# A change to a kernel

A Trainium2 kernel in raw Bass. Each change is traced through the code before it is run; then its result is given, and at the end why.

## The inputs

From the reference program:

~~~python
kernel_name = 'mk_seq_postln_d2_jaxref_r8_9c2f17'
~~~

The reference program's inputs, by name, type and shape:

~~~text
L0_attn_hidden_states: float32 [4, 512, 256]
L0_attn_Wq: float32 [2048, 256]
L0_attn_bq: float32 [2048]
L0_attn_Wk: float32 [512, 256]
L0_attn_bk: float32 [512]
L0_attn_Wv: float32 [512, 256]
L0_attn_bv: float32 [512]
L0_attn_Wo: float32 [256, 2048]
L0_ffn_select_weight: float32 [8, 256, 8]
L0_ffn_select_mean_diff: float32 [8, 256]
L0_ffn_imp_center: float32 [8]
L0_ffn_imp_slope: float32 [8]
L0_ffn_lora_update: float32 [8, 256, 8]
L0_ffn_lora_degen: float32 [8, 256, 8]
L0_ffn_bias_w: float32 [8, 256]
L0_ffn_debias_w: float32 [8, 256]
L1_attn_Wq: float32 [256, 256]
L1_attn_Wk: float32 [256, 256]
L1_attn_Wv: float32 [256, 256]
L1_attn_Wo: float32 [256, 256]
L1_attn_bo: float32 [256]
L1_ffn_G: float32 [256, 8]
L1_ffn_gate_w: float32 [8, 32, 256]
L1_ffn_up_w: float32 [8, 32, 256]
L1_ffn_down_w: float32 [8, 256, 32]
L1_ffn_lora_A: float32 [8, 16, 256]
L1_ffn_lora_B: float32 [8, 256, 16]
~~~

## The kernel

This version passes the check below. Parts that the changes do not touch are left out, as marked.

~~~python
from contextlib import ExitStack
import concourse.bass as bass
from concourse import mybir
F32 = mybir.dt.float32
F32R = mybir.dt.float32r
ALU = mybir.AluOpType
ACT = mybir.ActivationFunctionType
AX = mybir.AxisListType
P = 128
B, T, D = 4, 512, 256
KD = D // P
NT = T // P
# ... lines 13 to 27 left out
H1, DH1 = 16, 16
SCALE1 = DH1 ** -0.5
ROWS_S = 3 * DH1
HI_HI, LO_HI, HI_LO = slice(0, 2 * DH1, 2), slice(1, 2 * DH1, 2), slice(2 * DH1, 3 * DH1)
# ... lines 32 to 35 left out
SLOTS = 8
# ... lines 37 to 50 left out
def at_least(eng, sem, value):
    if not isinstance(value, int) or value > 0:
        eng.wait_ge(sem, value)
# ... lines 54 to 56 left out
    def __init__(self, eng, sem, each, b, n=0):
        self.eng, self.sem, self.base, self.n = eng, sem, each * b, n
# ... lines 59 to 77 left out
def layer0_attention(nc, a, kept, ctx):
    with ExitStack() as memory:
        def sb(name, shape, dt=F32):
            return memory.enter_context(nc.sbuf_tensor(name, [P] + shape, dt))
        def ps(name):
            return memory.enter_context(nc.psum_tensor(name, [P, 512], F32))
        def sem(name):
            return ctx.enter_context(nc.semaphore(name))
# ... lines 86 to 580 left out
                scale(b, 4)
                invert(b, 1)
                scaled_lo(b, 4)
                for n in range(5, H0):
                    scale(b, n)
                    if n % 2 == 1 and n > 5:
                        scaled_lo(b, n - 1)
                    if n == 5:
                        parts(b, 1)
                    if n in (6, 8, 10, 12):
                        map_lo(b, 4 + (n - 6) // 2)
                    if n in (9, 11) and more:
                        split_x(b + 1, (n - 9) // 2)
                    beside("project", n)
            dve.wait_ge(wk_in, 16)
            for k in range(KD):
                dve.tensor_copy(wkv_hi[:, k, 0:512], raw_k[:, k, :]).then_inc(wk_hi_ready, 1)
            for k in range(KD):
                split_x(0, k)
                split_keys(k)
            split_values()
            dve.wait_ge(kv_bias_in, 32)
            body(0, False, True)
            with dve.Fori(1, B - 1) as b:
                body(b, True, True)
            body(B - 1, True, False, beside)
            return residual, residual_stats, residual_merge
        first = First()
        first.sync, first.gpsimd, first.tensor, first.scalar, first.vector = sync, gpsimd, tensor, scalar, vector
        first.y_done, first.q_done, first.scaled, first.v_ready, first.sk_ready, first.zk_ready = y_done, q_done, scaled, v_ready, sk_ready, zk_ready
        first.kvT_done, first.sk_sum_step, first.xT_lo_ready, first.m_lo_ready = kvT_done, sk_sum_step, xT_lo_ready, m_lo_ready
        first.den_ready, first.res_ready, first.res_kept, first.stats_ready = den_ready, res_ready, res_kept, stats_ready
        return first
def by_tile(x):
    return x[:, :].rearrange("p (t o) -> p t o", o=1)
def over_last(x, n):
    return x.rearrange("p (a o) -> p a o", o=1).broadcast_to([x.shape[0], x.shape[1], n])
def over_tiles(x):
    return x.rearrange("p (o n) -> p o n", o=1).broadcast_to([P, NT, x.shape[1]])
def update_attention_experts(nc, a, kept, out, first):
    with ExitStack() as ctx:
        def sb(name, shape, dt=F32, parts=P):
            return ctx.enter_context(nc.sbuf_tensor(name, [parts] + shape, dt))
        def sem(name):
            return ctx.enter_context(nc.semaphore(name))
        xs, stats = kept.xs, kept.stats
        ident, ones, fw, md, slope, center, rank = kept.consts.values()
        fprod, fconst, down0, bo = kept.fprod, kept.fconst, kept.down0, kept.bo
        wqkv_hi, wqkv_lo = kept.wqkv_hi, kept.wqkv_lo
        wo = sb("wo1", [2, D])
        win_hi, win_lo = sb("win_hi", [KD, W1], F32R), sb("win_lo", [KD, W1], F32R)
        down1 = sb("down1", [3, D])
        half, ones_row, ones_row_ready = kept.half, kept.ones_row, sem("ones_row_ready")
        rstd1, xf, ssq, pr, gt, gmax, kmax, keep = kept.rstd1, kept.xf, kept.ssq, kept.pr, kept.gt, kept.gmax, kept.kmax, kept.keep
# ... lines 635 to 641 stand in the diff
        probs = kept.shared
        raw = probs[:, :, :].rearrange("p s n -> p (s n)")
        ctT, rsum, cx = sb("ctT", [T]), sb("rsum", [NT, 4]), sb("cx", [NT, D])
        xk = sb("xk", [2, NT, D])
        x3T_hi, x3T_lo = sb("x3T_hi", [KD, T], F32R), sb("x3T_lo", [KD, T], F32R)
        th, sg, uw = sb("th", [2, E1 * F1]), sb("sg", [E1 * F1]), sb("uw", [E1 * F1])
        hid = sb("hid", [NT, 3 * P])
        turned = sb("turned", [3, T])
        hidT = turned
        lgT = turned[0:E1, KD, :]
        pr2 = x1T[:, 0, 0:NT * E0 * S0].rearrange("p (t n) -> p t n", t=NT)
        rt = {n: sb(f"rt_{n}", [NT, E1]) for n in (
            "rel", "e", "sc", "eq1", "key1", "pick1", "less", "eq2", "key2", "pick2", "both", "w", "wh")}
        rm = {n: sb(f"rm_{n}", [NT]) for n in ("max", "sum", "rsum", "max1", "kmax1", "max2", "kmax2")}
        ln = {i: {"bn": sb(f"ln{i}_bn", [NT, 6]), "tmp": sb(f"ln{i}_tmp", [NT, 3]), "mean_neg": sb(f"ln{i}_mean_neg", [NT]), "shift": sb(f"ln{i}_shift", [NT]), "var": sb(f"ln{i}_var", [NT]),
                  "rstd": sb(f"ln{i}_rstd", [NT])} for i in (3, 4)}
        ln[2] = kept.ln2
        side = [ctx.enter_context(nc.psum_tensor(f"side{i}", [P, 512], F32)) for i in range(2)]
        side_k = [x[:, :].rearrange("p (k n) -> p k n", k=KD) for x in side]
        side_t = side_k
        bank_s = [ctx.enter_context(nc.psum_tensor(f"bank_s{i}", [P, 512], F32)) for i in range(2)]
        bank_st = [ctx.enter_context(nc.psum_tensor(f"bank_st{i}", [P, 512], F32)) for i in range(2)]
        bank_c = ctx.enter_context(nc.psum_tensor("bank_c", [P, 512], F32))
        bank_t = ctx.enter_context(nc.psum_tensor("bank_t", [P, 512], F32))
        banks = {0: side[0], 1: side[1], "n": bank_st[1], "t": bank_t}
        def selection(b, i):
            return "n" if b == 0 else i
        def update_home(b):
            return 0 if b < 2 else "t"
        def by_k(home):
            return banks[home][:, :].rearrange("p (k n) -> p k n", k=KD)
        def score_bank(b, u):
            return (bank_s + bank_st)[u % 4] if b == 0 and u < 4 * LEAD else bank_s[u % 2]
        last_banks = ((side[1], side[0]), (bank_s[0], bank_s[1]), (bank_st[0], bank_st[1]), (bank_c, bank_t))
        tile_banks = tuple(bank[:, 0:D] for bank in bank_s + bank_st)
        def half_tiles(i):
            return slice(2 * i, 2 * i + 2)
        def half_tokens(i):
# ... lines 680 to 686 stand in the diff
        pr_done, pr_ready, gate_step, zc_ready, ge_ready, gate_ready, hm_ready = (
            sem("pr_done"), sem("pr_ready"), sem("gate_step"), sem("zc_ready"), sem("ge_ready"), sem("gate_ready"), sem("hm_ready"))
        hmT_done, hmT_ready, up_done, r2_ready = sem("hmT_done"), sem("hmT_ready"), sem("up_done"), sem("r2_ready")
        bn_ready, merge_step, var_ready, rstd_ready, shift_ready, x_ready = (
            {i: sem(f"ln{i}_{n}_ready") for i in (2, 3, 4)} for n in ("bn", "merge", "var", "rstd", "shift", "x"))
        x2T_done, x2T_hi_ready, x2T_lo_ready, x2_kept = sem("x2T_done"), sem("x2T_hi_ready"), sem("x2T_lo_ready"), sem("x2_kept")
        qk_done, qk_hi_ready, qk_lo_ready = sem("qk_done"), sem("qk_hi_ready"), sem("qk_lo_ready")
        stack_in = [sem("stack_in0"), sem("stack_in1")]
        vp_done, v_ready = sem("vp_done"), sem("v1_ready")
        s_done, max_ready = sem("s_done"), sem("max_ready")
        nmax_hi_ready, nmax_lo_ready = sem("nmax_hi_ready"), sem("nmax_lo_ready")
        maxT_done, sh_ready, shift_in = sem("maxT_done"), sem("sh_ready"), sem("shift_in")
        st_done, p_ready, pv_done = sem("st_done"), sem("p_ready"), sem("pv_done")
        ct_ready, ctT_done, rsum_ready, cx_ready = sem("ct_ready"), sem("ctT_done"), sem("rsum_ready"), sem("cx_ready")
        wo_done, r3_ready = sem("wo_done"), sem("r3_ready")
        x3T_done, x3T_hi_ready, x3T_lo_ready = sem("x3T_done"), sem("x3T_hi_ready"), sem("x3T_lo_ready")
        up_in_done, gate_in_done = sem("up_in_done"), sem("gate_in_done")
        th_ready, uw_ready, sg_ready, hid_ready = sem("th_ready"), sem("uw_ready"), sem("sg_ready"), sem("hid_ready")
        lgT_done, lgT_ready, lg_done = sem("lgT_done"), sem("lgT_ready"), sem("lg_done")
        route_step, rel_ready, re_ready, w_ready = sem("route_step"), sem("rel_ready"), sem("re_ready"), sem("w_ready")
        hidT_done, hidT_ready, down_done, r4_ready = sem("hidT_done"), sem("hidT_ready"), sem("down_done"), sem("r4_ready")
        down1_in, stored = sem("down1_in"), [sem("stored0"), sem("stored1")]
        STACK_DMAS = 6
        def scores_beside(b, n, j):
            u = 4 * (n // 2 + LEAD) + j
            if u < 64:
                return [(b, u)]
            return [(b + 1, u - 64)] if b + 1 < B else []
        def expert_half(b):
            return 20 if b + 1 < B else 16
        block = ctx.enter_context(nc.Block())
        @block.sync
        def _(sp):
            first.sync(sp)
            def load_stack(b, i):
                half_, keys = divmod(i, 2)
                stack = ks if keys else qs
                base = ROW_TILE * half_
                hi_rows, lo_rows = ((HI_HI, LO_HI), HI_LO) if keys else ((HI_LO, HI_HI), LO_HI)
                def rows_out(src, rows_):
                    sp.dma_start(stack[base + rows_.start:base + rows_.stop:rows_.step, b % 2, :, :].bitcast(F32),
                                 src[:, i % 2, :].bitcast(F32)).then_inc(stack_in[half_], 16)
                at_least(sp, st_done, 64 * (b - 1))
                sp.wait_ge(qk_hi_ready, 4 * b + i + 1)
                for rows_ in hi_rows:
                    rows_out(qk_hi, rows_)
                sp.wait_ge(qk_lo_ready, 4 * b + i + 1)
                rows_out(qk_lo, lo_rows)
            def shift(b, g):
                sp.wait_ge(sh_ready, 4 * b + g + 1)
                heads = slice(4 * (g % 2), 4 * (g % 2) + 4)
                for i in range(2):
                    row = ROW_TILE * (g // 2) + ROWS_S + i
                    sp.dma_start(qs[row:row + 1, b % 2, heads, :].bitcast(F32), sh[4 * i:4 * i + 4, :].bitcast(F32)).then_inc(shift_in, 16)
# ... lines 741 to 758 left out
            def key_ones(parity):
                for half_ in range(2):
                    row = ROW_TILE * half_ + ROWS_S
                    sp.dma_start(ks[row:row + 2, parity, :, :].rearrange("p h (c m) -> p (h c) m", m=P).bitcast(F32),
                                 ones_row[:, :].rearrange("p (o m) -> p o m", o=1).broadcast_to([2, H1 // 2 * NT, P]).bitcast(F32)).then_inc(k_ones_in[parity], 16)
# ... lines 764 to 783 left out
        def _(pool):
            def rstd_x1(first_b, last_b):
                part = slice(NT * first_b, NT * last_b)
                pool.wait_ge(half_ready, 1)
                pool.wait_ge(first.stats_ready, last_b)
                pool.tensor_tensor(rstd1[:, part].rearrange("p (t o) -> p t o", o=1), stats[:, part, 1:2],
                                   half[:, part].rearrange("p (t o) -> p t o", o=1), ALU.pow).then_inc(rstd1_ready, last_b - first_b)
            def normalize_first():
                pool.wait_ge(rstd1_ready, 1)
                pool.wait_ge(first.res_kept, 1)
                for t in range(NT):
                    pool.tensor_scalar(xf[:, t, :], tile(xs, 0, t), tile(stats, 0, t)[:, 0:1], rstd1[:, t:t + 1], ALU.add, ALU.mult).then_inc(x1_ready, 1)
            def split_weights(i, n0, n1, hi, lo):
                pool.wait_ge(w_hi_ready, i + 1)
                pool.tensor_tensor(lo[:, :, :].rearrange("p k n -> p (k n)"), raw[:, n0:n1],
                                   hi[:, :, :].rearrange("p k n -> p (k n)").bitcast(F32), ALU.subtract).then_inc(w_lo_ready, 1)
            def rstd(i, b):
                pool.wait_ge(var_ready[i], b + 1)
                pool.tensor_tensor(ln[i]["rstd"][:, :], ln[i]["var"][:, :], half[:, 0:NT], ALU.pow).then_inc(rstd_ready[i], 1)
                pool.wait_ge(rstd_ready[i], b + 1)
                pool.tensor_tensor(ln[i]["shift"][:, :], ln[i]["mean_neg"][:, :], ln[i]["rstd"][:, :], ALU.mult).then_inc(shift_ready[i], 1)
            def hidden_update(b):
                pool.wait_ge(gate_ready, b + 1)
                for t in range(NT):
                    pool.tensor_tensor(hm[:, t, 0:E0 * R0].rearrange("p (n r) -> p n r", r=R0),
                                       pr[:, t, E0 * S0:E0 * (S0 + R0)].rearrange("p (n r) -> p n r", r=R0),
                                       over_last(hm[:, t, E0 * R0:U0], R0), ALU.mult).then_inc(hm_ready, 1)
            def keep_x2(b):
                pool.wait_ge(x2T_done, 2 * (b + 1))
                pool.wait_ge(kept.update_in, 32)
                pool.tensor_tensor(tiles(xs, b), xf[:, :, :], over_tiles(bo[:, :]), ALU.add).then_inc(x2_kept, 1)
            def body(b):
                if b + 1 < B:
                    rstd(2, b + 1)
                if b == 0:
                    rstd_x1(2, 3)
                if b > 0:
                    rstd(3, b - 1)
                if b + 1 < B:
                    keep_x2(b + 1)
                if b > 1:
                    rstd(4, b - 2)
                if b + 2 < B:
                    hidden_update(b + 2)
                if b == 0:
                    rstd_x1(3, 4)
                if b + 1 == B:
                    rstd(4, b - 1)
            def beside(stage, n):
                if stage == "setup":
                    pool.memset(half[:, :], -0.5).then_inc(half_ready, 1)
                if stage == "start":
                    rstd_x1(0, 2)
                    normalize_first()
                if stage == "keys summed":
                    hidden_update(0)
                    split_weights(0, 0, RAW_SPLIT, wqkv_hi, wqkv_lo)
                if stage == "scaled" and n == 7:
                    rstd(2, 0)
# ... lines 843 to 852 stand in the diff
            rstd(3, B - 1)
            rstd(4, B - 1)
        @block.tensor
        def _(pe):
            last_read = {}
            def take(bank):
                if bank in last_read:
                    pe.wait_ge(*last_read[bank])
            def turn(src, done, ready, b, i, home):
                pe.wait_ge(ready, NT * b + 2 * i + 2)
                take(home)
                for t in range(2):
                    for k in range(KD):
                        mm = pe.transpose(by_k(home)[:, k, t * P:(t + 1) * P], src[:, 2 * i + t, k * P:(k + 1) * P], ident[:, :])
                mm.then_inc(done, 1)
            def turn_x1(b, i):
                turn(xf, x1T_done, x1_ready, b, i, selection(b, i))
                last_read[selection(b, i)] = (x1T_ready, 2 * b + i + 1)
            def select(b, i):
                pe.wait_ge(x1T_ready, 2 * b + i + 1)
                take(selection(b, i))
                for t in range(2):
                    tok = (2 * i + t) * P
                    for k in range(KD):
                        mm = pe.matmul(by_k(selection(b, i))[:, t, 0:W0], x1T[:, k, tok:tok + P], fw[:, k, :], start=k == 0, stop=k == KD - 1)
                mm.then_inc(pr_done, 1)
                last_read[selection(b, i)] = (pr_ready, 2 * b + i + 1)
            def turn_hm(b):
                pe.wait_ge(hm_ready, NT * (b + 1))
                take(update_home(b))
                for t in range(NT):
                    mm = pe.transpose(banks[update_home(b)][0:U0, t * P:(t + 1) * P], hm[:, t, :], ident[:, :])
                mm.then_inc(hmT_done, 1)
                last_read[update_home(b)] = (hmT_ready, b + 1)
            def update(b, i):
                pe.wait_ge(hmT_ready, b + 1)
                take(i)
                for t in range(2):
                    tok = (2 * i + t) * P
                    mm = pe.matmul(side_t[i][:, t, :], hmT[:, tok:tok + P], down0[:, :], start=True, stop=True)
                mm.then_inc(up_done, 1)
                last_read[i] = (r2_ready, NT * b + 2 * i + 2)
            def turn_x2(b, i):
                turn(xf, x2T_done, x_ready[2], b, i, i)
                last_read[i] = (x2T_lo_ready, 2 * b + i + 1)
            def query_key(b, i):
                pe.wait_ge(w_lo_ready, 1)
                pe.wait_ge(x2T_lo_ready, 2 * (b + 1))
                take(i % 2)
                first = (i % 2) * D + (i // 2) * P
                cols = slice(first, first + P)
                n = 0
                for k in range(KD):
                    for lhs, rhs in split_passes(wqkv_hi[:, k, cols], wqkv_lo[:, k, cols], x2T_hi[:, k, :], x2T_lo[:, k, :]):
                        mm = pe.matmul(side[i % 2][:, :], lhs, rhs, start=n == 0, stop=n == 3 * KD - 1)
                        n += 1
                mm.then_inc(qk_done, 1)
                last_read[i % 2] = (qk_lo_ready, 4 * b + i + 1)
            def value(b, i):
                pe.wait_ge(x2T_lo_ready, 2 * (b + 1))
                take(i)
                for t in range(2):
                    tok = slice((2 * i + t) * P, (2 * i + t + 1) * P)
                    n = 0
                    for k in range(KD):
                        for lhs, rhs in split_passes(x2T_hi[:, k, tok], x2T_lo[:, k, tok], wqkv_hi[:, k, 2 * D:], wqkv_lo[:, k, 2 * D:]):
                            mm = pe.matmul(side_t[i][:, t, :], lhs, rhs, start=n == 0, stop=n == 3 * KD - 1)
                            n += 1
                mm.then_inc(vp_done, 1)
                last_read[i] = (v_ready, 2 * b + i + 1)
            def heads_of(h, rows_):
                first = ROW_TILE * (h // (H1 // 2))
                return slice(first, first + rows_), h % (H1 // 2)
            def score(b, h, t):
                if h % 8 == 0 and t == 0:
                    pe.wait_ge(stack_in[h // 8], 16 * STACK_DMAS * (b + 1))
                u = 4 * h + t
                at_least(pe, max_ready, 64 * b + u - (3 if b == 0 and u < 4 * LEAD else 1))
                part, slot = heads_of(h, ROWS_S)
                pe.matmul(score_bank(b, u)[:, :], qs[part, b % 2, slot, t * P:(t + 1) * P], ks[part, b % 2, slot, :],
                          start=True, stop=True).then_inc(s_done, 1)
            def turn_max(b, g):
                pe.wait_ge(nmax_lo_ready, 4 * b + g + 1)
                take("t")
                for t in range(NT):
                    mm = pe.transpose(bank_t[0:8, t * P:(t + 1) * P], nmax_parts[:, t, :].bitcast(F32), ident[:, :])
                mm.then_inc(maxT_done, 1)
                last_read["t"] = (sh_ready, 4 * b + g + 1)
            def turned_score(b, s, j):
                g, kt = divmod(s, 4)
                if b == 1 and s == 0 and j == 0:
                    pe.wait_ge(k_ones_in[1], 32)
                if kt == 0 and j == 0:
                    pe.wait_ge(shift_in, 32 * (4 * b + g + 1))
                if b == 0 and s == 0 and j < 2:
                    pe.wait_ge(max_ready, 4 * LEAD - 1 + j)
                h, u = 4 * g + j, 4 * s + j
                at_least(pe, p_ready, 64 * b + u - 1)
                part, slot = heads_of(h, ROWS_ST)
                pe.matmul(bank_st[u % 2][:, :], ks[part, b % 2, slot, kt * P:(kt + 1) * P], qs[part, b % 2, slot, :],
                          start=True, stop=True).then_inc(st_done, 1)
            def context(b, s):
                g, kt = divmod(s, 4)
                if s == 0:
                    pe.wait_ge(v_ready, 2 * (b + 1))
                    pe.wait_ge(v_ones_ready, 1)
                if kt == 0:
# ... lines 960 to 966 stand in the diff
                pe.wait_ge(ct_ready, 4 * b + g + 1)
                take("t")
                for t in range(NT):
                    mm = pe.transpose(bank_t[:, t * P:(t + 1) * P], ctT[:, t * P:(t + 1) * P], ident[:, :])
                mm.then_inc(ctT_done, 1)
                last_read["t"] = (cx_ready, 4 * b + g + 1)
            def out_project(b, c):
                pe.wait_ge(cx_ready, 4 * (b + 1))
                pe.wait_ge(wo_in, 16)
                take(c)
                for half_ in range(2):
                    for i in range(2):
                        mm = pe.matmul(side_t[c][:, half_, :], cx[:, 2 * half_ + i, c * P:(c + 1) * P], wo[:, i, :], start=i == 0, stop=i == 1)
                mm.then_inc(wo_done, 1)
                last_read[c] = (r3_ready, 2 * b + c + 1)
            def out_project_last(b):
                pe.wait_ge(cx_ready, 4 * (b + 1))
                for t in range(NT):
                    c, half_ = divmod(t, 2)
                    for i in range(2):
                        mm = pe.matmul(tile_banks[t], cx[:, 2 * half_ + i, c * P:(c + 1) * P], wo[:, i, :], start=i == 0, stop=i == 1)
                    mm.then_inc(wo_done, 1)
            def turn_x3(b, i):
                turn(xk[:, b % 2], x3T_done, x_ready[3], b, i, i)
                last_read[i] = (x3T_lo_ready, 2 * b + i + 1)
            def route(b):
                pe.wait_ge(x3T_lo_ready, 2 * (b + 1))
                take("t")
                n = 0
                for k in range(KD):
                    for lhs, rhs in split_passes(win_hi[:, k, WA + WB:], win_lo[:, k, WA + WB:], x3T_hi[:, k, :], x3T_lo[:, k, :]):
                        mm = pe.matmul(bank_t[0:E1, :], lhs, rhs, start=n == 0, stop=n == 3 * KD - 1)
                        n += 1
                mm.then_inc(lgT_done, 1)
            def turn_logits(b):
                pe.wait_ge(lgT_ready, b + 1)
                for t in range(NT):
                    mm = pe.matmul(bank_t[:, t * E1:(t + 1) * E1], lgT[:, t * P:(t + 1) * P], ident[0:E1, 0:E1], start=True, stop=True)
                mm.then_inc(lg_done, 1)
                last_read["t"] = (rel_ready, b + 1)
            def expert_part(b, t, cols, bank, done):
                tok = slice(t * P, (t + 1) * P)
                n = 0
                for k in range(KD):
                    for lhs, rhs in split_passes(x3T_hi[:, k, tok], x3T_lo[:, k, tok], win_hi[:, k, cols], win_lo[:, k, cols]):
                        mm = pe.matmul(bank[:, 0:cols.stop - cols.start], lhs, rhs, start=n == 0, stop=n == 3 * KD - 1)
                        n += 1
                mm.then_inc(done, 1)
            def expert_up(b, t):
                take(0)
                expert_part(b, t, slice(WA, WA + WB), side[0], up_in_done)
                last_read[0] = (uw_ready, NT * b + t + 1)
            def expert_gate(b, t):
                take(1)
# ... lines 1021 to 1050 left out
            def body(b):
                more, most, back, back2 = b + 1 < B, b + 2 < B, b > 0, b > 1
                e = expert_half(b)
                for n in range(2 * SUBS):
# ... lines 1055 to 1071 left out
                    if n in (12, 13) and more:
                        value(b + 1, n - 12)
# ... lines 1074 to 1109 left out
                mm.then_inc(fsum_done, 1)
                last_read["n"] = (fconst_ready, 1)
            maps = 8 * (B - 1)
            def beside(stage, n):
                if stage == "key":
                    if n == 0:
                        constant_sums()
                    if n in (1, 2):
                        turn_x1(0, n - 1)
                    if n == 3:
                        select(0, 0)
                if stage == "query":
                    if n == 0:
                        select(0, 1)
                    if n == 6:
                        take("n")
                    if n == 7:
                        last_read[0] = (first.m_lo_ready, maps + 1)
                        turn_hm(0)
                    if n == 8:
                        take(0)
                    if n == 10:
                        last_read[0] = (first.m_lo_ready, maps + 3)
                        pe.wait_ge(kept.update_in, 32)
                        update(0, 0)
                    if n == 13:
                        last_read[1] = (first.m_lo_ready, maps + 4)
                        update(0, 1)
                if stage == "project":
                    if n == 3:
                        take(0)
                    if n == 5:
                        take(1)
                    if n == 10:
                        last_read[0] = (first.m_lo_ready, maps + 7)
                        turn_x2(0, 0)
                    if n == 12:
                        last_read[1] = (first.m_lo_ready, maps + 8)
                        turn_x2(0, 1)
                    if n == 14:
                        query_key(0, 0)
            first.tensor(pe, beside)
            query_key(0, 1)
            for i in range(2):
                turn_x1(1, i)
            for i in range(2):
                select(1, i)
            value(0, 0)
            pe.wait_ge(first.scaled, H0 * B)
            pe.wait_ge(first.den_ready, 2 * B)
            last_read["t"] = (first.res_ready, B)
            for h in range(LEAD):
                for t in range(NT):
                    score(0, h, t)
                if h == 0:
# ... lines 1165 to 1175 stand in the diff
            for b in range(B):
                body(b)
            context(B - 1, SUBS - 1)
            turn_context(B - 1, 3)
            pe.wait_ge(ct_ready, 4 * B)
            out_project_last(B - 1)
            for i in range(2):
                turn_x3(B - 1, i)
            route(B - 1)
            turn_logits(B - 1)
            expert_gate(B - 1, 0)
            expert_up(B - 1, 0)
            for t in range(1, NT):
                if t == NT - 1:
                    pe.wait_ge(rel_ready, B)
                expert_part(B - 1, t, slice(WA, WA + WB), last_banks[t][1], up_in_done)
                expert_part(B - 1, t, slice(0, WA), last_banks[t][0], gate_in_done)
            for c in range(3):
                turn_hidden(B - 1, c)
            expert_out_last(B - 1)
        @block.scalar
        def _(act):
            def normalize(i, b, x, ts=range(NT)):
                act.wait_ge(shift_ready[i], b + 1)
                for t in ts:
                    act.activation(x[:, t, :], x[:, t, :], ACT.Identity, bias=ln[i]["shift"][:, t:t + 1],
                                   scale=ln[i]["rstd"][:, t:t + 1]).then_inc(x_ready[i], 1)
            def x1T_out(b, i):
                act.wait_ge(x1T_done, 2 * b + i + 1)
                act.activation(x1T[:, :, half_tokens(i)], by_k(selection(b, i)), ACT.Copy).then_inc(x1T_ready, 1)
            def squares(b, ts):
                act.wait_ge(x1_ready, NT * (b + 1))
                at_least(act, hm_ready, NT * b)
                at_least(act, up_done, 2 * b)
                for t in ts:
                    act.activation(squared[:, t, :], xf[:, t, :], ACT.Square, accum_out=ssq[:, t:t + 1]).then_inc(ssq_ready, 1)
            def gate_exp(b):
                act.wait_ge(zc_ready, b + 1)
                act.activation(gt["e"][:, :, :], gt["zc"][:, :, :], ACT.Exp, scale=-1.0).then_inc(ge_ready, 1)
            def hmT_out(b):
                act.wait_ge(hmT_done, b + 1)
                act.activation(hmT[:, :], banks[update_home(b)][0:U0, :], ACT.Copy).then_inc(hmT_ready, 1)
            def x2T_out(b, i):
                act.wait_ge(x2T_done, 2 * b + i + 1)
                if b == 0:
                    act.wait_ge(first.kvT_done, B)
                    act.wait_ge(first.sk_sum_step, (NT - 1) * B)
                act.activation(x2T_hi[:, :, half_tokens(i)], side_k[i], ACT.Copy).then_inc(x2T_hi_ready, 1)
            def qk_out(b, i):
                act.wait_ge(qk_done, 4 * b + i + 1)
                at_least(act, stack_in[1 - i // 2], 16 * STACK_DMAS * (b + i // 2))
                act.activation(qk_hi[:, i % 2, :], side[i % 2][:, :], ACT.Copy).then_inc(qk_hi_ready, 1)
            def value_out(b, i):
                act.wait_ge(v_ones_ready, 1)
                at_least(act, pv_done, SUBS * (b - 1))
                act.wait_ge(vp_done, 2 * b + i + 1)
                act.activation(v[:, b % 2, half_tiles(i), :, 0:DH1], side[i][:, :].rearrange("p (t h d) -> p t h d", t=2, d=DH1),
                               ACT.Copy).then_inc(v_ready, 1)
            def exponentials(b, s, js):
                if 0 in js:
                    at_least(act, pv_done, SUBS * b + s - 1)
                for j in js:
                    u = 4 * s + j
                    act.wait_ge(st_done, 64 * b + u + 1)
                    act.activation(probs[:, u % SLOTS, :], bank_st[u % 2][:, :], ACT.Exp, scale=SCALE1).then_inc(p_ready, 1)
# ... lines 1241 to 1244 left out
            def context_out(b, g):
                act.wait_ge(pv_done, SUBS * b + 4 * g + 4)
                at_least(act, ctT_done, 4 * b + g)
                act.activation(ctT[:, :], bank_c[:, :], ACT.Copy).then_inc(ct_ready, 1)
# ... lines 1249 to 1264 left out
            def body(b):
                more, most, back, back2 = b + 1 < B, b + 2 < B, b > 0, b > 1
                e = expert_half(b)
                for n in range(2 * SUBS):
# ... lines 1269 to 1287 left out
                    if n in (12, 13) and more:
                        value_out(b + 1, n - 12)
                    if n == 13 and back:
                        lgT_out(b - 1)
                    if n in (14, 15) and more:
                        qk_out(b + 1, n - 12)
                    if n in (16, 17) and most:
                        x1T_out(b + 2, n - 16)
                    if n == (16 if more else 15) and back:
                        route_exp(b - 1)
                    if n in (17, 18) and most:
                        squares(b + 2, (0, 1) if n == 17 else (2, 3))
                    if n in (20, 21) and back2:
                        normalize(4, b - 2, xk[:, b % 2], (0, 1) if n == 20 else (2, 3))
                    if n in (e + 1, e + 3, e + 5, e + 7) and back:
                        tanh(b - 1, (n - e) // 2)
                    if n == 24 and most:
                        gate_exp(b + 2)
                    if n == 27 and more:
                        shift_out(b + 1, 0)
                    if n == 30 and most:
                        hmT_out(b + 2)
                    if n in (e + 9, e + 10, e + 11) and back:
                        hidden_out(b - 1, n - e - 9)
            def split_weights(i, n0, n1, hi):
                act.wait_ge(raw_in[i], 16)
                act.activation(hi[:, :, :].rearrange("p k n -> p (k n)"), raw[:, n0:n1], ACT.Copy).then_inc(w_hi_ready, 1)
            def beside(stage, n):
                if stage == "key":
                    if n == 0:
                        act.wait_ge(kept.consts_in, 16 * len(kept.consts))
                        act.wait_ge(first.xT_lo_ready, KD * B)
                        act.activation(ones_row[:, :], ones[0:2, :], ACT.Copy).then_inc(ones_row_ready, 1)
                    if n in (1, 2):
                        x1T_out(0, n - 1)
                    if n == 2:
                        squares(0, range(NT))
                if stage == "state":
                    act.wait_ge(first.sk_ready, NT * B)
                    act.wait_ge(first.v_ready, NT * B)
                    split_weights(0, 0, RAW_SPLIT, wqkv_hi)
                if stage == "query":
                    if n == 3:
                        gate_exp(0)
                    if n == 7:
                        hmT_out(0)
                if stage == "project":
                    if n in (9, 10):
                        normalize(2, 0, xf, (0, 1) if n == 9 else (2, 3))
                    if n in (12, 14):
                        x2T_out(0, (n - 12) // 2)
            first.scalar(act, beside)
            for i in range(2):
                qk_out(0, i)
            for i in range(2):
                x1T_out(1, i)
            squares(1, range(NT))
            value_out(0, 0)
# ... lines 1346 to 1355 stand in the diff
                body(b)
            context_out(B - 1, 3)
            normalize(4, B - 2, xk[:, (B - 2) % 2])
            normalize(3, B - 1, xk[:, (B - 1) % 2])
            for i in range(2):
                x3T_out(B - 1, i)
            lgT_out(B - 1)
            route_exp(B - 1)
            for t in range(NT):
                tanh(B - 1, t, last_banks[t][0])
            for c in range(3):
                hidden_out(B - 1, c)
            normalize(4, B - 1, xk[:, (B - 1) % 2])
        @block.vector
        def _(dve):
            def normalize_x1(b, ts=range(NT)):
                dve.wait_ge(rstd1_ready, b + 1)
                at_least(dve, x2_kept, b)
                for t in ts:
                    dve.tensor_scalar(xf[:, t, :], tile(xs, b, t), tile(stats, b, t)[:, 0:1],
                                      rstd1[:, NT * b + t:NT * b + t + 1], ALU.add, ALU.mult).then_inc(x1_ready, 1)
            def first_max(step, values, eq, top):
                step(dve.tensor_reduce(top[:, :], values, AX.X, ALU.max))
                step(dve.tensor_tensor(eq[:, :, :], values, over_last(top[:, :], E0), ALU.is_equal))
            def first_pick(step, key, eq, mask, ktop):
                step(dve.tensor_tensor(key[:, :, :], eq[:, :, :], over_tiles(rank[:, :]), ALU.mult))
                step(dve.tensor_reduce(ktop[:, :], key[:, :, :], AX.X, ALU.max))
                step(dve.tensor_tensor(mask[:, :, :], key[:, :, :], over_last(ktop[:, :], E0), ALU.is_equal))
            GATE_STEPS = 14
            def projections(b, i):
                dve.wait_ge(pr_done, 2 * b + i + 1)
                dve.tensor_tensor(pr[:, half_tiles(i), :], by_k(selection(b, i))[:, :, 0:W0],
                                  fconst[:, :].rearrange("p (o n) -> p o n", o=1).broadcast_to([P, 2, W0]), ALU.subtract).then_inc(pr_ready, 1)
            def gate_distances(b):
                step = Steps(dve, gate_step, GATE_STEPS, b)
                dve.wait_ge(pr_ready, 2 * (b + 1))
                step(dve.tensor_tensor(pr2[:, :, :], pr[:, :, 0:E0 * S0], pr[:, :, 0:E0 * S0], ALU.mult))
                dve.tensor_reduce(gt["score"][:, :, :], pr2[:, :, :].rearrange("p t (n s) -> p t n s", s=S0), AX.X, ALU.add)
                dve.wait_ge(ssq_ready, NT * (b + 1))
                step(dve.scalar_tensor_tensor(out=gt["dist"][:, :, :], in0=pr[:, :, W0 - E0:W0], scalar=-2.0,
                                              in1=over_last(ssq[:, :], E0), op0=ALU.mult, op1=ALU.add))
            def gate_inverse(b):
                step = Steps(dve, gate_step, GATE_STEPS, b, 2)
                step(dve.reciprocal(gt["rdist"][:, :, :], gt["dist"][:, :, :]))
            def gate_scores(b):
                step = Steps(dve, gate_step, GATE_STEPS, b, 3)
                step(dve.tensor_tensor(gt["rel"][:, :, :], gt["score"][:, :, :], gt["rdist"][:, :, :], ALU.mult))
                step(dve.tensor_tensor(gt["cent"][:, :, :], gt["rel"][:, :, :], over_tiles(center[:, :]), ALU.subtract))
                step(dve.tensor_tensor(gt["z"][:, :, :], gt["cent"][:, :, :], over_tiles(slope[:, :]), ALU.mult))
                dve.tensor_scalar(gt["zc"][:, :, :], gt["z"][:, :, :], Z_MIN, None, ALU.max).then_inc(zc_ready, 1)
            def gate_largest(b):
                step = Steps(dve, gate_step, GATE_STEPS, b, 6)
                dve.wait_ge(ge_ready, b + 1)
                step(dve.tensor_scalar(gt["e1"][:, :, :], gt["e"][:, :, :], 1.0, None, ALU.add))
                step(dve.reciprocal(gt["gate"][:, :, :], gt["e1"][:, :, :]))
# ... lines 1411 to 1451 left out
            def split_maxima(b, g):
# ... lines 1453 to 1456 left out
                dve.tensor_tensor(nmax_parts[:, :, 4:8], nmax[:, g, :, :], nmax_parts[:, :, 0:4].bitcast(F32), ALU.subtract).then_inc(nmax_lo_ready, 1)
            def context_out(b, g):
# ... lines 1459 to 1462 left out
                dve.reciprocal(rsum[:, :, :].rearrange("p t (j o) -> p t j o", o=1), tj[:, :, :, DH1:DH1 + 1]).then_inc(rsum_ready, 1)
                dve.wait_ge(rsum_ready, 4 * b + g + 1)
                for t in range(NT):
                    cp = dve.tensor_tensor(cx[:, t, 4 * g * DH1:4 * (g + 1) * DH1].rearrange("p (j d) -> p j d", d=DH1),
                                           tj[:, t, :, 0:DH1], over_last(rsum[:, t, :], DH1), ALU.mult)
# ... lines 1468 to 1708 left out
class Kept:
    CONSTS = (("ident", [P]), ("ones_pp", [P]), ("fw", [KD, W0]), ("md", [KD, 2 * E0]), ("slope", [E0]), ("center", [E0]), ("rank", [E0]))
    def __init__(self, nc, ctx):
        def sb(name, shape, dt=F32, parts=P, home=ctx):
            return home.enter_context(nc.sbuf_tensor(name, [parts] + shape, dt))
# ... lines 1714 to 1734 left out
        self.qs, self.ks = sb("qs", [2, H1 // 2, T], F32R), sb("ks", [2, H1 // 2, T], F32R)
# ... lines 1736 to 1767 left out
def laid_out(i):
# ... lines 1769 to 1771 left out
    def by_place(w):
        return w.reshape(D, 2, H1 // 2, DH1).swapaxes(2, 3).reshape(D, D)
# ... lines 1774 to 1815 left out
~~~

## The check

Each version is built for the chip and then run in the instruction-level simulator with its race detector on. The run must end, and the outputs must be finite and agree with the reference within bounds. A version can fail by a data race, a semaphore race, a deadlock, NaN or inf, wrong values, a read of memory that it has not written, or a refusal by the build. The simulator fills memory that was never written with NaN and refuses most reads of bytes that still belong to an earlier tile. The race detector takes semaphore waits and drains, with what follows from them, as order. Queue order serves between TensorE's matmuls and transposes, except in the row-tile case below; on another engine it does not order a compute instruction's write after an earlier compute instruction's read, whatever the distance. It also counts as data races, when nothing orders them, two engines on one PSUM bank and 32-partition quadrant, reads included; two matmuls from different row tiles of one tiling mode into one bank and quadrant; and two Pool instructions in which different Q7 cores both read or both write the same 16 partitions, the cores being counted from each operand's start partition. A wait on an engine's compute instruction covers its earlier compute instructions. Most reads of SBUF or PSUM bytes last written under another tensor's name are refused, padding included.

## Change 1, to the kernel above

~~~diff
--- before.py
+++ after.py
@@ -635,7 +635,7 @@
         hm, hmT, x1T, squared = kept.hm, kept.hmT, kept.x1T, kept.squared
         x2T_hi, x2T_lo, qk_hi, qk_lo = kept.x2T_hi, kept.x2T_lo, kept.qk_hi, kept.qk_lo
         qs, ks = kept.qs, kept.ks
-        v = sb("v1", [2, NT, H1, 32])
+        v = sb("v1", [2, NT, H1, DH1 + 1])
         nmax = sb("nmax", [4, NT, 4])
         nmax_parts = sb("nmax_parts", [NT, 8], F32R)
         sh = sb("sh", [T], F32R, parts=8)
@@ -680,7 +680,7 @@
             return slice(2 * P * i, 2 * P * (i + 1))
         wo_in, raw_in = sem("wo1_in"), kept.raw_in
         w_hi_ready, w_lo_ready = sem("w1_hi_ready"), sem("w1_lo_ready")
-        half_ready, zeros_ready, v_ones_ready, k_ones_in = sem("half_ready"), sem("zeros_ready"), sem("v_ones_ready"), [sem("k_ones_in0"), sem("k_ones_in1")]
+        half_ready, v_ones_ready, k_ones_in = sem("half_ready"), sem("v_ones_ready"), [sem("k_ones_in0"), sem("k_ones_in1")]
         fprod_ready, fsum_done, fconst_ready = sem("fprod_ready"), sem("fsum_done"), sem("fconst_ready")
         rstd1_ready, x1_ready = sem("rstd1_ready"), sem("x1_ready")
         x1T_done, x1T_ready, ssq_ready = sem("x1T_done"), sem("x1T_ready"), sem("ssq_ready")
@@ -843,10 +843,9 @@
             first.gpsimd(pool, beside)
             keep_x2(0)
             pool.wait_ge(first.y_done, H0 * B)
-            pool.memset(v[:, :, :, :, :], 0.0).then_inc(zeros_ready, 1)
-            pool.wait_ge(zeros_ready, 1)
             pool.memset(v[:, :, :, :, DH1:DH1 + 1], 1.0).then_inc(v_ones_ready, 1)
             hidden_update(1)
+            pool.wait_ge(nmax_lo_ready, 1)
             split_weights(1, RAW_SPLIT, RAW_END, win_hi, win_lo)
             for b in range(B):
                 body(b)
@@ -960,7 +959,7 @@
                     at_least(pe, ct_ready, 4 * b + g)
                 pe.wait_ge(p_ready, 64 * b + 4 * s + 4)
                 for j in range(4):
-                    mm = pe.matmul(bank_c[32 * j:32 * j + 32, :], v[:, b % 2, kt, 4 * g + j, :], probs[:, (4 * s + j) % SLOTS, :],
+                    mm = pe.matmul(bank_c[32 * j:32 * j + DH1 + 1, :], v[:, b % 2, kt, 4 * g + j, :], probs[:, (4 * s + j) % SLOTS, :],
                                    start=kt == 0, stop=kt == 3)
                 mm.then_inc(pv_done, 1)
             def turn_context(b, g):
@@ -1165,11 +1164,11 @@
                     query_key(0, 2)
                 if h == 1:
                     query_key(0, 3)
-                if h == 2:
-                    value(0, 1)
                 if h == 4:
                     turn_max(0, 0)
                 if h == 5:
+                    value(0, 1)
+                if h == 6:
                     turn_hm(1)
             pe.wait_ge(k_ones_in[0], 32)
             pe.wait_ge(first.res_ready, B)
@@ -1346,10 +1345,10 @@
             gate_exp(1)
             for i in (2, 3):
                 qk_out(0, i)
-            value_out(0, 1)
             act.wait_ge(first.y_done, H0 * B)
             split_weights(1, RAW_SPLIT, RAW_END, win_hi)
             shift_out(0, 0)
+            value_out(0, 1)
             hmT_out(1)
             act.wait_ge(w_lo_ready, 2)
             for b in range(B):
~~~

### Trace

1. The diff, hunk by hunk.
 - `v` shrinks from `[2, NT, H1, 32]` to `[2, NT, H1, 17]`.
 - Semaphore `zeros_ready` is dropped.
 - Pool: the zero memset of `v` and its wait go; a wait `nmax_lo_ready >= 1` comes before `split_weights(1, ...)`.
 - PE `context`: the output becomes `bank_c[32 * j:32 * j + 17, :]`, and the stationary operand has 17 columns.
 - PE lead loop: `value(0, 1)` moves from h 2 to h 5, and `turn_hm(1)` from h 5 to h 6.
 - ACT: `value_out(0, 1)` moves after `shift_out(0, 0)`.

2. Size and bytes of `v`. Old: 2*4*16*32*4 = 16384 bytes per partition. New: 2*4*16*17*4 = 8704. Space shrinks. `value_out` writes `0:DH1`, columns 0 to 15, and Pool writes column 16, so all 17 columns have a writer. `context` at s = 0 waits `v_ready` 2*(b+1) and `v_ones_ready` 1, so both writers precede the reads. Without the zero memset, is the ones memset still after the old users of that memory? `pool.wait_ge(first.y_done, H0 * B)` stays ahead of it. `value_out` itself waits `v_ones_ready`. Closed as far as printed lines go.

3. The new Pool wait. Could it form a cycle? `nmax_lo_ready` 1 comes from DVE `split_maxima(0, 0)`, which needs the maxima of heads 0 to 3, u = 0..15. PE scores those after `stack_in[0]` reaches 96, fed by `qk_out(0, 0)` and `qk_out(0, 1)`; none of these printed steps needs `w_lo_ready` 2. ACT waits `w_lo_ready` 2 only after `hmT_out(1)`. Pool's `hidden_update(1)` stays before the new wait. The DVE order around `split_maxima` is left out; no printed line closes a cycle.

4. The moved PE and ACT pieces. PE now issues `turn_max(0, 0)` at h = 4, `value(0, 1)` at h = 5 and `turn_hm(1)` at h = 6. ACT does `qk_out(0, 3)`, `split_weights(1)`, `shift_out(0, 0)`, `value_out(0, 1)`, `hmT_out(1)`, the same order. `value(0, 1)` takes bank 1, last read by `qk_lo_ready` 4 from `query_key(0, 3)` at h = 1. `turn_hm(1)` takes bank 0, last read by `v_ready` 1 from `value(0, 0)`. `v_ready` counts 1 then 2 in ACT order. No wait points backwards.

5. Does h = 6 occur? The value of `LEAD` is left out. With `LEAD` 6, `hmT_done` would never reach 2 and ACT would stop. In `body`, though, `shift_out(b + 1, 0)` stands at n = 27, and head 3 of b+1 is scored at n//2 = 19 - LEAD: n = 26, 27 for 6, n = 24, 25 for 7, n = 22, 23 for 8. The maxima, their split and the turn must come first, which points to 7 or 8. This stays a minor doubt.

6. The narrower output. With j = 0..3, `context` writes partitions 0-16, 32-48, 64-80 and 96-112 of `bank_c`. Partitions 17-31, 49-63, 81-95 and 113-127 get nothing. Before, 32 stationary columns with zeros in 17 to 31 filled them. Does `start=True` fill the rest? The Trainium skill's PSUM page says that only bits are cleared or set on the inactive partitions of a written quadrant; their data are untouched.

7. Who reads those partitions? ACT `context_out(0, 0)` waits `pv_done` 4 and runs `act.activation(ctT[:, :], bank_c[:, :], ACT.Copy)` over all 128 partitions. Is another writer of `bank_c` printed before it? `last_banks` uses it only in the ending of batch B - 1; `score_bank` uses `bank_s` and `bank_st`; `banks` does not hold it. So 60 partitions are read that were never written under the name `bank_c`. They hold either bytes of an earlier PSUM tensor of `layer0_attention` or the NaN fill. The later reads `tj[:, :, :, DH1:DH1 + 1]` and `0:DH1` skip those columns, but the copy and the transpose of `ctT` have already read them.

8. Tile positions: starts 0, 32, 64, 96 are unchanged and 17 rows stay in one quadrant, so the matmul operand form holds. `bank_c` reuse is still gated by `ct_ready`, which closes a PE against ACT race.

9. Weighing: the full-bank copy of `bank_c` meets unwritten partitions on every schedule, at b = 0, g = 0. A stop at h = 6 is possible only with a smaller `LEAD`. The forecast is a refused read of memory that this tensor never wrote, with NaN on the way as the nearest alternative label.

Verdict before the run: it reads memory that it has not written, or goes out of bounds (chance of passing: 4 in 100).

### Result

The version read memory that it had not written, or went out of bounds.

~~~text
RuntimeError: Attempt to read data for psum tensor bank_c (id: 14) accessed memory that's potentially conflicting with
  - bank_y (line 113, 
~~~

## Trying a fix

Steps 6 and 7 found it: `bank_c` (id 14) is the bank that `context_out(0, 0)` copies whole, and `bank_y` (line 113, message cut there) is the older name on its 60 unwritten partitions. A repair can write them once; PE can before its first `context`.

~~~diff
--- before.py
+++ after.py
@@ -959,4 +959,7 @@
                     at_least(pe, ct_ready, 4 * b + g)
                 pe.wait_ge(p_ready, 64 * b + 4 * s + 4)
+                if b == 0 and s == 0:
+                    for t in range(NT):
+                        pe.transpose(bank_c[:, t * P:(t + 1) * P], ident[:, :], ident[:, :])
                 for j in range(4):
                     mm = pe.matmul(bank_c[32 * j:32 * j + DH1 + 1, :], v[:, b % 2, kt, 4 * g + j, :], probs[:, (4 * s + j) % SLOTS, :],
~~~

Four transposes of `ident` fill all 128 partitions and 512 columns of `bank_c` with finite values. Queue order puts them before the 17-row matmuls, whose `start` leaves other partitions alone; `pv_done` covers them for ACT. The waits already ahead of them guarded the old full-height write. The padding is copied and transposed, but the printed readers skip it. The remaining risks are the smaller `v`, which likely moves later tensors onto other old bytes, and the unseen `LEAD`. Chance of passing: 80 in 100.

The patched version passed the check.

The run confirms that one write of the whole `bank_c` by PE cures the fault, and that the smaller `v`, the moves and the added wait pass beside it; no hunk was tested alone. It was not run on a chip. The patch gives up nothing of the change, but adds four PE transposes, and the padding holds identity values instead of zeros.

## Why change 1 failed

The deciding rule is the check's: most reads of bytes last written under another tensor's name are refused, as ACT's copy of `bank_c` is here. Before the change, the zero memset of `v` protected these lines: columns 17 to 31 held zeros, and the 32-wide output wrote them into the rest of each quadrant of `bank_c` before ACT's copy.

On a chip, harm is unlikely, though not run. `tj[:, t, :, 0:DH1]` and `tj[:, :, :, DH1:DH1 + 1]` skip the stale columns. Finite leftovers times the identity's zeros add nothing to the used ones. A leftover NaN or inf is not settled here, and the values left there are not printed.

The trace in hindsight. The forecast was right. Steps 6 and 7 decided it, by setting 17 written rows per group against the full-bank copy. Step 4 is false in "bank 0, last read by `v_ready` 1 from `value(0, 0)`": `query_key(0, 2)` comes later, at h = 0, and sets `last_read[0]` to `(qk_lo_ready, 3)`. Its no-backward-wait conclusion still holds.

Step 3 rested on left-out DVE lines, step 5 on the unprinted `LEAD`, and the close of step 2 on printed lines alone. The patched version keeps the smaller `v`, the `nmax_lo_ready` wait and the moves to h = 5 and h = 6, and its run ended, so none of these stops it in the simulator. The message settles step 7's alternative: older bytes rather than only the NaN fill.

To carry over. When a matmul's output is narrowed to fewer partitions than its slot, list every reader of the bank and check that each partition it takes has been written under that tensor's name before the read, since unwritten partitions can keep an earlier tensor's data. A reader of the full range may stay, as in the patch, if something has written the rest.
